# A change to a kernel

A Trainium2 kernel in raw Bass. Each change is traced through the code before it is run; then its result is given, and at the end why.

## The inputs

From the reference program:

~~~python
kernel_name = 'mk_conv_seq_d2_conv_nchw64_685f7f'
~~~

The reference program's inputs, by name, type and shape:

~~~text
x: float32 [32, 64, 56, 56]
L0_conv_W2: float32 [8, 8, 36]
L0_conv_b2: float32 [64]
L0_conv_W3: float32 [8, 8, 120]
L0_conv_b3: float32 [64]
L0_conv_beta2: float32 [1, 64, 1, 1]
L0_conv_beta3: float32 [1, 64, 1, 1]
L1_conv_w_inside: float32 [64, 64, 1, 1]
L1_conv_gamma1: float32 [64]
L1_conv_beta1: float32 [64]
L1_conv_mean1: float32 [64]
L1_conv_var1: float32 [64]
L1_conv_w_dw: float32 [64, 1, 3, 3]
L1_conv_gamma2: float32 [64]
L1_conv_beta2: float32 [64]
L1_conv_mean2: float32 [64]
L1_conv_var2: float32 [64]
~~~

## The kernel

This version passes the check below. Parts that the changes do not touch are left out, as marked.

~~~python
from contextlib import ExitStack
import numpy as np
import concourse.bass as bass
import concourse.mybir as mybir
F32 = mybir.dt.float32
F32R = mybir.dt.float32r
ALU = mybir.AluOpType
ACT = mybir.ActivationFunctionType
AX = mybir.AxisListType
C, H, W = 64, 56, 56
HW = H * W
G, CPG = 8, 8
EPS = 1e-5
NCH = 7
NX = 4
CH = HW // NCH
EARLY = 8
SPLIT_AT = 12
FOLD_AT = 24
FIRST = (slice(0, CH), slice(CH, 3 * CH), slice(3 * CH, HW))
NT = 25
HALF_KEYS = 24
PAIR = 2 * NT - 1
QC = 392
SC = 448
CT = HW // SC
NP = 3
SPARE = 1.6
WARM_FROM, WARM_SHARE, WARM_EACH = 400, 0.85, 175
GROUPS = [range(a, b) for a, b in ((0, 4), (4, 8), (8, 12), (12, 16), (16, 19), (19, 22), (22, 25))]
LAST_GROUPS = GROUPS[:-1] + [range(22, 24), range(24, 25)]
BATCHES = [range(0, 7), range(7, 13), range(13, 19), range(19, 25)]
RING = 10
HALF = 1536
POOL_OF = (2, 2, 2, 2, 2, 1, 0)
POOLED = [t for g, (r, m) in enumerate(zip(GROUPS, POOL_OF)) for t in (r[:m] if g else r[1:1 + m])]
POOLED_IN = 5
LAT = 60
HALO_LAST = (3, 4, 5, 6, 7, 8, 0, 1, 2)
LAST_ORDER = (3, 0, 2, 1)
TOP = 16
BELOW = ((16, 22), (22, 28))
HELPED = (6, 7, 8)
ZW = 400
SUM = -1
def base(n):
    return PAIR * (n // 2) + (NT - 1) * (n % 2)
def keys_of(n, t):
    return t if n % 2 == 0 else t - 1 if t else HALF_KEYS
def tiles_of(s):
    p, r = divmod(s, PAIR)
    return ([(2 * p, r)] if r < NT else []) + ([(2 * p + 1, r - NT + 1)] if r >= NT - 1 else [])
def groups(n, n_img):
    return LAST_GROUPS if n == n_img - 1 else GROUPS
def group_of(t):
    return next(g for g, r in enumerate(GROUPS) if t in r)
def piece(m):
    s, c = divmod(m, NP)
    cuts = ((0, 3, 6, 7), (0, 2, 5, 7), (0, 1, 4, 7))[s % 3]
    k, bank = divmod(CT * s + cuts[c], 3)
    return s, cuts[c], cuts[c + 1], k, bank
def chunks(k, total):
    return [divmod(i, CT) for i in range(3 * k, min(3 * k + 3, CT * total))]
def copies(k, total):
    s, j = divmod(min(3 * k + 3, CT * total) - 1, CT)
    return next(m for m in range(NP * s, NP * s + NP) if piece(m)[1] <= j < piece(m)[2]) + 1
def scored(s):
    return (CT * s + 2) // 3
def group_of(t):
    return next(g for g, r in enumerate(GROUPS) if t in r)
def batch_of(t):
    return next(b for b, r in enumerate(BATCHES) if t in r)
class Fill:
    def __init__(self, kind, n, i, j, first, last, n_img):
        self.kind, self.n, self.i, self.j, self.first, self.last = kind, n, i, j, first, last
        tiles = BATCHES[i] if kind == "g" else groups(n, n_img)[i] if kind == "o" else GROUPS[i]
        width = {"g": 1, "o": 2, "z": 4}[kind]
        tiles = [t for t in tiles if kind != "z" or t not in POOLED]
        if kind == "z" and i == POOLED_IN:
            tiles.append(SUM)
        self.units = [[(t, h) for h in range(width)] for t in tiles]
def plan(n_img):
# ... lines 83 to 85 left out
    for n in range(n_img):
# ... lines 87 to 89 left out
        for g, r in enumerate(groups(n, n_img)):
            o = [Fill("o", n, g, p, base(n) + r[-1], 0, n_img) for p in range(4)]
            z = [Fill("z", n, g, i, base(n) + GROUPS[g][-1], 0, n_img) for i in range(2)] if g < len(GROUPS) else []
            main += o[:2] + z + o[2:] if n == n_img - 1 and g == len(GROUPS) - 1 else o + z
    adds = [(n, t, h) for n in range(n_img) for t in POOLED for h in range(2)]
    conv = [(n, step) for n in range(n_img - 1) for step in range(20)]
# ... lines 96 to 101 left out
    n_s = n_m = n_nm = n_r = n_ev = n_a = 0
    cur, at, mode = None, 0, 0
    cols = {"S": 128, "g": 128, "o": 64, "z": 32}
    def units_at(f, after):
        t, h = f.units[after][0]
        return end_add.get((f.n, POOLED[-1], f.j), inf) + LAT if t == SUM else 0.0
    while n_a < 2 * total or main or cur is not None or n_ev < len(fills) or adds or conv:
        t_s = inf
        s_now = 3 * n_s // CT
        if n_s < n_buf:
            before = n_s - 2 if mode == 128 or 3 * n_s / CT - n_a / 2 < SPARE else n_s - 1
            t_s = max(tp, end_m.get(copies(before, total) - 1, inf) + LAT if before >= 0 else -inf)
        t_op, pick = inf, None
        if cur is not None:
            t_op = max(tp, units_at(fills[cur], at))
        else:
            k = len(fills)
            free = -inf if k < 2 else cleared.get(k - 2, inf) + LAT
            if pre and pre[0].last < s_now:
                pick = pre
            elif main and max(end_p2.get(main[0].first, inf) + LAT, free) <= tp:
                pick = main
            elif pre and pre[0].first < s_now:
                pick = pre
            elif main:
                pick = main
            if pick:
                f = pick[0]
                t_op = max(tp, free, 0 if f.kind == "g" else max(end_p2.get(f.first, inf) + LAT, units_at(f, 0)))
        best_p = min(t_s, t_op)
        t_a = inf
        if n_a < 2 * total:
            s, part = divmod(n_a, 2)
            if n_a == 0:
                t_a = max(ta, end_nm.get(0, inf) + LAT)
            elif n_a == 2 * total - 1:
                t_a = max(ta, end_r.get(total - 1, inf) + LAT)
            elif part == 1:
                t_a = max(ta, end_nm.get(s + 1, inf) + LAT)
            else:
                t_a = max(ta, end_r.get(s - 1, inf) + LAT)
        cv = []
        if n_m < NP * total and n_m // NP == n_nm:
            s = n_m // NP
            free = -inf
            if s >= RING:
                for m, u in tiles_of(s - RING):
                    free = max(free, group_end.get((m, group_of(u)), inf) + LAT)
                    if u in POOLED:
                        free = max(free, end_add.get((m, u, 1), inf) + LAT)
            cv.append((max(td, end_s.get(piece(n_m)[3], inf) + LAT, free), 2, "M"))
        elif n_nm < total:
            cv.append((max(td, end_m[NP * n_nm + NP - 1] + LAT), 0, "nm"))
        if n_r < total:
            cv.append((max(td, end_a.get(n_r, inf) + LAT), 1, "r"))
        if n_ev < len(fills) and n_ev in ended:
            cv.append((max(td, t_fill[n_ev] + LAT), 1.5, "ev"))
        best_v = min(cv) if cv else (inf, 9, "")
        cg = []
        if adds:
            n, t, h = adds[0]
            free = -inf
            if t == POOLED[0] and n:
                free = summed.get((n - 1, h), inf) + LAT
            cg.append((max(tg, end_p2.get(base(n) + t, inf) + LAT, free), 0, "add"))
        if conv:
            cg.append((max(tg, image_end.get(conv[0][0], inf) + 20000), 1, "conv"))
        best_g = min(cg) if cg else (inf, 9, "")
        now = min(best_p, t_a, best_v[0], best_g[0])
        if now == inf:
            raise ValueError("the plan is stuck")
        if t_a == now:
            ta = t_a + (2810 if n_a % 2 or n_a == 0 else 2893)
            if n_a == 0:
                end_a[0] = ta
            elif n_a == 2 * total - 1:
                end_p2[total - 1] = ta
            elif n_a % 2:
                end_a[n_a // 2 + 1] = ta
            else:
                end_p2[n_a // 2 - 1] = ta
            n_a += 1
        elif best_p == now:
            if main and main[0].first == GROUPS[0][-1] and main[0].j == 0 and best_p - tp > WARM_FROM:
                pe.append(("warm", int((best_p - tp) * WARM_SHARE / WARM_EACH), len(fills)))
            kind = "S" if t_s <= t_op else fills[cur].kind if cur is not None else pick[0].kind
            turn = 0 if cols[kind] == mode else 200 if kind == "S" else 140
            mode = cols[kind]
            if kind == "S":
                tp = t_s + sum(200 * len(tiles_of(s)) for s, _ in chunks(n_s, total)) + turn
# ... lines 192 to 194 left out
            else:
                if cur is None:
                    fills.append(pick.pop(0))
                    cur, at = len(fills) - 1, 0
                f = fills[cur]
                pe.append(("op", cur, at))
                tp = t_op + (224 if kind == "g" else 658) + turn
                t_fill[cur] = tp + 160
                at += 1
                if at == len(f.units):
                    ended[cur] = (3 * n_s - 1) // CT
                    if f.kind == "z" and f.j == 1:
                        group_end[f.n, f.i] = tp + 160
                    if f.kind == "z" and f.i == POOLED_IN:
                        summed[f.n, f.j] = tp + 160
                    cur = None
        elif best_v[0] == now:
            t, _, what = best_v
            if what == "M":
# ... lines 214 to 216 left out
                n_m += 1
            elif what == "nm":
                td = end_nm[n_nm] = t + 150
                dve.append(("nm", n_nm))
                n_nm += 1
            elif what == "r":
                td = end_r[n_r] = t + 160
                dve.append(("r", n_r))
                n_r += 1
            else:
                td = cleared[n_ev] = t + 560
                f = fills[n_ev]
                if f.kind == "z" and f.i == len(GROUPS) - 1 and f.j == 1:
                    image_end[f.n] = td
                dve.append(("ev", n_ev))
                n_ev += 1
        else:
            t, _, what = best_g
            if what == "add":
                n, t_, h = adds.pop(0)
                tg = end_add[n, t_, h] = t + (1700 if t_ == POOLED[0] else 3600)
                pool.append(("add", (n, t_), h))
            else:
                n, step = conv.pop(0)
                tg = t + (3600 if step == 0 or step % 2 and step > 1 else 1620)
                pool.append(("conv", n, step))
    return pe, dve, pool, fills, ended, max(tp, ta, td, tg)
def layer0(nc, ctx, memory, a, x, yd, hld, n_img):
    def sb(name, shape, dt=F32):
        return memory.enter_context(nc.sbuf_tensor("l0_" + name, shape, dt))
    def sem(name):
        return ctx.enter_context(nc.semaphore("l0_" + name))
    X2 = [sb(f"X2{i}", [128, HW]) for i in range(NX)]
    XH = [sb(f"XH{i}", [128, CH], F32R) for i in range(2)]
    XX = [sb(f"XX{i}", [128, CH], F32R) for i in range(4)]
    P2 = [sb(f"P2{i}", [128, 2, CH]) for i in range(3)]
    XB = [sb(f"XB{i}", [128, 4, CH]) for i in range(3)]
    U = [sb(f"U{i}", [128, 4, CH]) for i in range(3)]
    self_ = sb("self", [128, 3, 128])
    sel = sb("sel", [128, 3, 128], F32R)
    R = sb("R", [128, 32])
    vec = sb("vec", [128, 3])
    Mm = sb("Mm", [128, 128])
    W3 = sb("W3", [128, 2, 128])
    W2 = sb("W2", [128, 2, 128])
    W1 = sb("W1", [128, 2, 128])
    WT = sb("WT", [128, 2, 128])
    be3 = sb("be3", [128, 2, 128])
    be2 = sb("be2", [128, 2, 128])
    bias = sb("bias", [128, 4])
    bt = sb("bt", [128, 2])
    YO = [sb(f"YO{i}", [128, HW]) for i in range(2)]
    TH = sb("TH", [128, HW // 4])
    HO = [sb(f"HO{i}", [128, HW // 4], F32R) for i in range(2)]
    LO = [sb(f"LO{i}", [128, HW // 4], F32R) for i in range(2)]
    SEL = memory.enter_context(nc.psum_tensor("l0_SEL", [128, 2, 2, 512], F32))
    TY = [memory.enter_context(nc.psum_tensor(f"l0_TY{i}", [128, 512], F32)) for i in range(4)]
    s_vec = sem("vec")
    s_sel = sem("sel")
    s_w3 = sem("w3")
    s_w2 = sem("w2")
    s_mm = sem("mm")
    s_b = sem("b")
    s_l0 = [sem(f"lfirst{i}") for i in range(2)]
    s_ld = [sem(f"ld{i}") for i in range(NX)]
    s_st = [sem(f"st{i}") for i in range(2)]
    s_th = sem("th")
    s_hl = [sem(f"hl{i}") for i in range(2)]
    v_sel = sem("vsel")
    v_w = sem("vw")
    v_b = sem("vb")
    v_wt = sem("vwt")
    p_w = sem("pw")
    p_sel = sem("psel")
    p_t = sem("pt")
    p_y = sem("py")
    a_s = sem("as")
    g_m = sem("gm")
    g_x = sem("gx")
    g_h = sem("gh")
    v_t = sem("vt")
    NU = NCH * n_img
    def t_use(u, j):
        return 4 * u + j + max(0, u - 1)
    def y_use(u):
        return 4 * min(u + 2, NU) + u
    def cols(u):
        return slice((u % NCH) * CH, (u % NCH + 1) * CH)
    def stored(e):
        for n in range(max(0, n_img - 2), n_img):
            e.wait_ge(s_st[n % 2], 64 * (n // 2 + 1))
            e.wait_ge(s_hl[n % 2], 128 * (n // 2 + 1))
    def selected(e):
        e.wait_ge(a_s, 3 * NU)
    def multiplied(e):
        e.wait_ge(v_t, t_use(NU - 1, 3) + 1)
    def closed(e, last):
        e.wait_ge(v_t, y_use(NU - 1 if last else NU - 2) + 1)
    def sync(e, early, small):
        def load(n):
            if n >= NX:
                e.wait_ge(g_x, NCH * (n - NX + 1))
            for b in range(4):
                c = 32 * (b // 2)
                e.dma_start(X2[n % NX][32 * b:32 * b + 32, :], x[n, c:c + 32]).then_inc(s_ld[n % NX], 16)
        def load_first(part):
            w = FIRST[part]
            for b in range(4):
                c = 32 * (b // 2)
                e.dma_start(X2[0][32 * b:32 * b + 32, w], x[0, c:c + 32, w]).then_inc(s_l0[part] if part < 2 else s_ld[0], 16)
        def split_out(n):
            e.wait_ge(g_h, 2 * n + 2)
            for part, t in enumerate((HO[n % 2], LO[n % 2])):
                for j in range(4):
                    w = slice(HW // 4 * j, HW // 4 * (j + 1))
                    e.dma_start(hld[n, part, :, w], t[32 * j:32 * j + 32, :].bitcast(F32)).then_inc(s_hl[n % 2], 16)
        load_first(0)
        for k in range(2):
            e.dma_start(be3[64 * k:64 * k + 64, :, :].rearrange("p m c -> p (m c)"),
                        a["be3"][k].partition_broadcast(64)).then_inc(s_w3, 16)
        e.dma_start(W3[:, :, :], a["W3"]).then_inc(s_w3, 16)
        e.dma_start(W2[:, :, :], a["W2"]).then_inc(s_w2, 16)
        load_first(1)
        for dst, src in ((bias[:, :], a["bias"]), (R[:, :], a["R"])):
            e.dma_start(dst, src).then_inc(s_b, 16)
        load_first(2)
        small()
        for n in range(1, min(NX, n_img)):
            load(n)
        for n in range(n_img):
            e.wait_ge(v_t, y_use(NCH * n + NCH - 1) + 1)
            if n >= 1:
                e.wait_ge(g_h, 2 * n)
            for j in range(4):
                w = slice(HW // 4 * j, HW // 4 * (j + 1))
                for m in range(2):
                    e.dma_start(TH[32 * j + 16 * m:32 * j + 16 * m + 16, :], YO[n % 2][32 * m:32 * m + 16, w])\
                     .then_inc(s_th, 16)
            for m in range(4):
                e.dma_start(yd[n, 16 * m:16 * m + 16], YO[n % 2][32 * m:32 * m + 16, :]).then_inc(s_st[n % 2], 16)
            if n + NX < n_img:
                load(n + NX)
            if n >= 1:
                split_out(n - 1)
            if EARLY <= n < EARLY + 2 * len(early) and (n - EARLY) % 2 == 0:
                for i in range(2):
                    e.wait_ge(s_st[i], 64)
                    e.wait_ge(s_hl[i], 128)
                early[(n - EARLY) // 2]()
        split_out(n_img - 1)
        stored(e)
    def gpsimd(e):
        def masked(u):
            n = u // NCH
            if u in (0, 1):
                e.wait_ge(s_l0[u], 64)
            elif u % NCH == (3 if n == 0 else 0):
                e.wait_ge(s_ld[n % NX], 64 * (n // NX + 1))
            if u >= 2:
                e.wait_ge(g_x, u - 1)
            e.tensor_scalar(XH[u % 2][:, :], X2[n % NX][:, cols(u)], vec[:, 1:2], 0.0, ALU.mult, ALU.add)\
             .then_inc(g_m, 1)
        def parts(u):
            e.wait_ge(g_m, u + 1)
            if u >= 4:
                e.wait_ge(p_sel, 3 * (u - 3))
            e.tensor_tensor(XX[u % 4][:, :], X2[(u // NCH) % NX][:, cols(u)], XH[u % 2][:, :].bitcast(F32),
                            ALU.subtract).then_inc(g_x, 1)
        def split(n):
            e.wait_ge(s_th, 128 * (n + 1))
            if n >= 2:
                e.wait_ge(s_hl[n % 2], 128 * (n // 2))
            e.tensor_copy(HO[n % 2][:, :], TH[:, :]).then_inc(g_h, 1)
            e.wait_ge(g_h, 2 * n + 1)
            e.tensor_tensor(LO[n % 2][:, :], TH[:, :], HO[n % 2][:, :].bitcast(F32), ALU.subtract).then_inc(g_h, 1)
        e.wait_ge(s_vec, 16)
        masked(0)
        for u in range(NU):
            if u == 0:
                parts(0)
            if u + 1 < NU:
                masked(u + 1)
            if u:
                parts(u)
            n, r = divmod(u - SPLIT_AT, NCH)
            if r == 0 and n >= 0:
                split(n)
        for n in range(max(0, (NU - 1 - SPLIT_AT) // NCH + 1), n_img):
            split(n)
    def scalar(e, roots):
        e.dma_start(vec[:, :], a["vec"]).then_inc(s_vec, 16)
        e.dma_start(self_[:, :, :], a["sel"]).then_inc(s_sel, 16)
        for k in range(2):
            e.dma_start(be2[64 * k:64 * k + 64, :, :].rearrange("p m c -> p (m c)"),
                        a["be2"][k].partition_broadcast(64)).then_inc(s_w2, 16)
        for dst, src in ((Mm[:, :], a["Mm"]), (W1[:, :, :], a["W1"])):
            e.dma_start(dst, src).then_inc(s_mm, 16)
        e.wait_ge(s_vec, 16)
        roots(vec[0:65, 2:3], vec[:, 2:3])
        for u in range(NU):
            e.wait_ge(p_sel, 3 * u + 1)
            if u >= 3:
                e.wait_ge(p_t, 2 * (u - 2))
            e.activation(P2[u % 3][:, :, :], SEL[:, (3 * u) % 2, :, 0:CH], ACT.Square, bias=vec[:, 0:1])\
             .then_inc(a_s, 1)
            for k in range(2):
                e.wait_ge(p_sel, 3 * u + 2 + k)
                if u >= 3 and k == 0:
                    e.wait_ge(v_t, t_use(u - 3, 3) + 1)
                e.activation(XB[u % 3][:, k::2, :], SEL[:, (3 * u + 1 + k) % 2, :, 0:CH], ACT.Copy).then_inc(a_s, 1)
    def vector(e, fold, ahead_of_last):
        e.wait_ge(s_sel, 16)
        e.tensor_copy(sel[:, :, :], self_[:, :, :]).then_inc(v_sel, 1)
        e.wait_ge(s_w3, 48)
        e.scalar_tensor_tensor(out=W3[:, :, :], in0=W3[:, :, :], scalar=0.1, in1=be3[:, :, :], op0=ALU.mult, op1=ALU.mult)\
         .then_inc(v_w, 1)
        e.wait_ge(s_w2, 48)
        e.tensor_tensor(W2[:, :, :], W2[:, :, :], be2[:, :, :], ALU.mult).then_inc(v_w, 1)
        e.wait_ge(p_w, 1)
        e.tensor_copy(WT[:, :, :].rearrange("p m c -> p (m c)"), TY[0][:, 0:256]).then_inc(v_wt, 1)
        e.wait_ge(s_b, 32)
        e.scalar_tensor_tensor(out=bt[:, 1:2], in0=bias[:, 2:3], scalar=0.1, in1=bias[:, 3:4], op0=ALU.mult, op1=ALU.mult)\
         .then_inc(v_b, 1)
        e.wait_ge(v_wt, 1)
        e.wait_ge(v_b, 1)
        e.scalar_tensor_tensor(out=bt[:, 0:1], in0=bias[:, 0:1], scalar=bias[:, 1:2], in1=bt[:, 1:2], op0=ALU.mult, op1=ALU.add)\
         .then_inc(v_b, 1)
        e.wait_ge(v_b, 2)
        def outer(u, j):
            e.wait_ge(p_t, 2 * u + j // 2 + 1)
            e.wait_ge(a_s, 3 * u + 2 + j % 2)
            if u >= 3:
                e.wait_ge(p_y, u - 2)
            e.tensor_tensor(U[u % 3][:, j, :], TY[t_use(u, j) % 4][:, 0:CH], XB[u % 3][:, j, :], ALU.mult)\
             .then_inc(v_t, 1)
        def close(u):
            n = u // NCH
            e.wait_ge(p_y, u + 1)
            if u % NCH == 0 and n >= 2:
                e.wait_ge(s_st[n % 2], 64 * (n // 2))
                e.wait_ge(s_th, 128 * (n - 1))
            e.tensor_scalar(YO[n % 2][:, cols(u)], TY[y_use(u) % 4][:, 0:CH], bt[:, 0:1], None, ALU.add)\
             .then_inc(v_t, 1)
        for u in range(NU):
            for j in range(4):
                outer(u, j)
            if u >= 1:
                close(u - 1)
            if u >= FOLD_AT:
                fold(u - FOLD_AT)
        e.wait_ge(g_x, NU)
        ahead_of_last()
        close(NU - 1)
    def tensor(e, ahead_of_last):
        def select(u, s):
            i = 3 * u + s
            if s == 0:
                e.wait_ge(g_x, u + 1)
            if i >= 2:
                e.wait_ge(a_s, i - 1)
            for h in range(2):
                r = slice(64 * h, 64 * h + 64)
                ins = e.matmul(SEL[:, i % 2, h, 0:CH], sel[r, s, :], XX[u % 4][r, :], start=True, stop=True)
            ins.then_inc(p_sel, 1)
        def products(u, h):
            if h == 0:
                e.wait_ge(a_s, 3 * u + 1)
            k = t_use(u, 2 * h + 1)
            if k >= 4:
                e.wait_ge(v_t, k - 3)
            for j in range(2):
                r = slice(64 * j, 64 * j + 64)
                ins = e.matmul(TY[t_use(u, 2 * h + j) % 4][:, 0:CH], WT[r, h, :], P2[u % 3][r, h, :],
                               start=True, stop=True)
            ins.then_inc(p_t, 1)
        def sums(u):
            e.wait_ge(v_t, max(t_use(u, 3) + 1, y_use(u) - 3))
            for m in range(4):
                ins = e.matmul(TY[y_use(u) % 4][32 * m:32 * m + 32, 0:CH], R[:, :], U[u % 3][:, m, :],
                               start=True, stop=True)
            ins.then_inc(p_y, 1)
        e.wait_ge(s_mm, 32)
        e.matmul(TY[0][:, 0:256], Mm[:, :], W1[:, :, :].rearrange("p m c -> p (m c)"), start=True, stop=False)
        e.wait_ge(v_sel, 1)
        select(0, 0)
        select(0, 1)
        e.wait_ge(v_w, 1)
        e.matmul(TY[0][:, 0:256], Mm[:, :], W3[:, :, :].rearrange("p m c -> p (m c)"), start=False, stop=False)
        e.wait_ge(v_w, 2)
        e.matmul(TY[0][:, 0:256], Mm[:, :], W2[:, :, :].rearrange("p m c -> p (m c)"), start=False, stop=True)\
         .then_inc(p_w, 1)
        select(0, 2)
        e.wait_ge(s_b, 32)
        e.wait_ge(v_wt, 1)
        for u in range(NU):
            ahead = u + 1 < NU
            if ahead and u:
                select(u + 1, 0)
            products(u, 0)
            if u == 0:
                select(1, 0)
            if ahead:
                select(u + 1, 1)
            products(u, 1)
            if ahead:
                select(u + 1, 2)
            if u >= 1:
                sums(u - 1)
        selected(e)
        ahead_of_last()
        sums(NU - 1)
    return sync, gpsimd, scalar, vector, tensor, stored, multiplied, closed
def build(nc, a, out, n_img):
    x = a["x"].rearrange("n c h w -> n c (h w)")
    out = out.rearrange("n c h w -> n c (h w)")
    yd = nc.dram_tensor("yd", (n_img, C, HW), F32, kind="Internal").ap()
    hld = nc.dram_tensor("hld", (n_img, 2, 32, HW), F32, kind="Internal").ap()
# ... lines 534 to 537 left out
    with ctx:
        def sb(name, shape, dt=F32):
            return ctx.enter_context(nc.sbuf_tensor("at_" + name, shape, dt))
        def sem(name):
            return ctx.enter_context(nc.semaphore("at_" + name))
        THM = [sb(f"THM{i}", [128, HW], F32R) for i in range(2)]
        THS = sb("THS", [128, 2 * HALF], F32R)
        THL = sb("THL", [128, 2, 128], F32R)
        YT = [sb(f"YT{i}", [65, 896]) for i in range(2)]
        GT = [sb(f"GT{i}", [128, NT, C]) for i in range(2)]
        ZC = sb("ZC", [98, 32])
        MX = sb("MX", [128, 4, NP])
        NM = sb("NM", [128, 4])
        ZS = sb("ZS", [128, 4])
        RZ = sb("RZ", [128, 4])
        ones = sb("ones", [128, 3, 32])
        WG = sb("WG", [65, C])
# ... lines 555 to 559 left out
        with memory:
            l0_sync, l0_gpsimd, l0_scalar, l0_vector, l0_tensor, l0_stored, l0_multiplied, l0_closed = layer0(
                nc, ctx, memory, a, x, yd, hld, n_img)
        ring = sb("ring", [128, RING, HW])
        ACC = sb("ACC", [128, 4, QC])
        ZACC = sb("ZACC", [128, 2, ZW])
        OUTB = sb("OUTB", [128, HW // 2])
        CIN = sb("CIN", [128, 30, 58])
        ZB = sb("ZB", [128, 30, 56])
        ZP = sb("ZP", [128, HW])
        last = n_img - 1
        OUTL = GT[1 - last % 2][:, :, :].rearrange("p t c -> p (t c)")[:, 0:HW // 2]
        CINL = ZP[:, 0:30 * 58].rearrange("p (r w) -> p r w", w=58)
        taps = ring[:, (total - RING) % RING, 0:9 * 128].rearrange("p (v c) -> p v c", c=128)
        ZT = ring[:, (total - RING) % RING, 9 * 128:9 * 128 + 2 * ZW]
        helped = [ring[:, (total - RING + 1 + k // 2) % RING, HW // 2 * (k % 2):HW // 2 * (k % 2 + 1)].rearrange("p (r w) -> p r w", w=W)
                  for k in range(len(HELPED))]
        spread = THL[:, :, :].bitcast(F32).rearrange("p i (k c) -> p (i k) c", c=64)
        PS = ctx.enter_context(nc.psum_tensor("at_S", [128, 2, 3, 512], F32))
        AV = [ctx.enter_context(nc.psum_tensor(f"at_AV{i}", [128, 512], F32)) for i in range(2)]
        att = nc.dram_tensor("att", (2, C, HW), F32, kind="Internal").ap()
        zd = nc.dram_tensor("zd", (2, HW), F32, kind="Internal").ap()
        rzd = nc.dram_tensor("rzd", (2, HW), F32, kind="Internal").ap()
# ... lines 583 to 625 left out
        def added(n, t, h):
            return 2 * (len(POOLED) * n + POOLED.index(t)) + h + 1
        def ready_at(n):
            return ended[index["o" if n == last else "z", n, len(groups(n, n_img)) - 1, 3 if n == last else 1]]
        def yt_of(k):
            if k in (2, 3):
                return THM[1][0:65, 896 * (k - 2):896 * (k - 1)].bitcast(F32)
            return YT[k % 2][:, :]
        def last_store(e, h):
            for done, lo, hi in ((1, 0, W * TOP), (3, W * TOP, HW // 2)):
                e.wait_ge(v_fin, done)
                e.dma_start(out[last, :, HW // 2 * h + lo:HW // 2 * h + hi], OUTL[64 * h:64 * h + 64, lo:hi])\
                 .then_inc(s_out, 16)
        @block.sync
        def _(e):
            def thm(n):
                if n >= 2:
                    e.wait_ge(pe_s, scored(base(n - 2) + NT))
                elif n == 1:
                    e.wait_ge(pe_f, index["g", 0, 3, 0] + 1)
                for blk in range(4):
                    e.dma_start(THM[n % 2][32 * blk:32 * blk + 32, :].bitcast(F32), hld[n, blk % 2]).then_inc(s_thm[n % 2], 16)
            def ths(n, h):
                lo, hi = (0, HALF) if h == 0 else (HALF, 2 * HALF)
                if n >= 1:
                    e.wait_ge(pe_s, scored(base(n - 1) + (n - 1) % 2 + (12 if h == 0 else 24)))
                for blk in range(4):
                    e.dma_start(THS[32 * blk:32 * blk + 32, lo:hi].bitcast(F32), hld[n, blk // 2, :, lo:hi])\
                     .then_inc(s_ths[h], 16)
            def thl(n):
                if n >= 2:
                    e.wait_ge(pe_s, scored(PAIR * (n // 2 - 1) + NT))
                i = n % 2
                for blk in range(4):
                    e.dma_start(THL[32 * blk:32 * blk + 32, i, 64 * i:64 * i + 64].bitcast(F32),
                                hld[n, blk // 2, :, 2 * HALF:]).then_inc(s_thl, 16)
            def yt(n, b):
                k = 4 * n + b
                if k >= 4:
                    k_ = k - 2 if k >= 6 else k - 4
                    e.wait_ge(pe_f, index["g", k_ // 4, k_ % 4, 0] + 1)
                r = BATCHES[b]
                lo, hi = 128 * r[0], min(128 * (r[-1] + 1), HW)
                e.dma_start(yt_of(k)[0:64, 0:hi - lo], yd[n, :, lo:hi]).then_inc(s_yt[k % 2], 16)
            def acc_out(n, kind, i):
                e.wait_ge(v_ev, index[kind, n, len(GROUPS) - 1, i] + 1)
                if kind == "o":
                    for h in range(2):
                        q = 4 * h + i
                        e.dma_start(att[n % 2, :, QC * q:QC * q + QC], ACC[64 * h:64 * h + 64, i, :])\
                         .then_inc(s_acc, 16)
                else:
                    for j in range(4):
                        q = 4 * i + j
                        e.dma_start(zd[n % 2, QC * q:QC * q + QC].rearrange("(o q) -> o q", o=1),
                                    ZACC[32 * j:32 * j + 1, i, 0:QC]).then_inc(s_acc, 16)
            def z_in(n):
                e.wait_ge(s_acc, 256 * (n + 1))
                e.dma_start(ZC[:, :], zd[n % 2].rearrange("(p f) -> p f", f=32)).then_inc(s_zc, 16)
            def z_out(n):
                e.wait_ge(v_rc, n + 1)
                e.dma_start(rzd[n % 2].rearrange("(p f) -> p f", f=32), ZC[:, :]).then_inc(s_rz, 16)
            def conv_in(n):
                if n == 0:
                    e.wait_ge(g_ms, 9)
                else:
                    e.wait_ge(g_done, n)
                halves = [(slice(64 * h, 64 * h + 64), *((0, 29, 1) if h == 0 else (27, 56, 0)), h) for h in range(2)]
                for p, r0, r1, d0, h in halves:
                    e.dma_start(CIN[p, d0:d0 + 29, 1:57],
# ... lines 696 to 702 left out
                for p, r0, r1, d0, h in halves:
                    e.dma_start(OUTB[p, :], yd[n, :, HW // 2 * h:HW // 2 * (h + 1)]).then_inc(s_ob, 16)
            def store(n):
                e.wait_ge(g_done, n + 1)
                for h in range(2):
                    e.dma_start(out[n, :, HW // 2 * h:HW // 2 * (h + 1)], OUTB[64 * h:64 * h + 64, :])\
                     .then_inc(s_out, 16)
            def last_in():
                if last:
                    e.wait_ge(pe_f, index["o", last - 1, len(GROUPS) - 1, 3] + 1)
                for h in range(2):
                    e.dma_start(OUTL[64 * h:64 * h + 64, :], yd[last, :, HW // 2 * h:HW // 2 * (h + 1)]).then_inc(s_ol, 16)
            def last_taps():
                e.wait_ge(pe_f, index["z", last, group_of(NT - RING), 1] + 1)
                if NT - RING in POOLED:
                    e.wait_ge(g_add, added(last, NT - RING, 1))
                e.dma_start(taps, a["taps"]).then_inc(s_tap, 16)
            def last_out():
                e.wait_ge(v_bd, 5)
                e.wait_ge(v_sc, 2)
                e.dma_start(CINL[0:64, 29, 1:57], CINL[64:128, 1, 1:57]).then_inc(s_halo, 16)
                e.dma_start(CINL[64:128, 0, 1:57], CINL[0:64, 28, 1:57]).then_inc(s_halo, 16)
                last_store(e, 0)
# ... lines 726 to 750 left out
            def first_keys(h):
                for blk in range(2 * h, 2 * h + 2):
                    e.dma_start(THM[0][32 * blk:32 * blk + 32, :].bitcast(F32), hld[0, blk % 2]).then_inc(s_thm[0], 16)
            def shared_keys():
                e.wait_ge(g_ms, 7)
                for n in range(2):
                    thl(n)
            def first_y(h):
                e.wait_ge(g_yt, 3)
                for b in range(2 * h, 2 * h + 2):
                    yt(0, b)
            early = [lambda: first_keys(0), lambda: first_keys(1), lambda: ths(0, 0), lambda: ths(0, 1),
                     shared_keys, lambda: first_y(0), lambda: first_y(1)]
            def small():
                for dst, src in ((bn1[0:64, 4, :], a["wg"]), (w9[:, :], a["w9"])):
                    e.dma_start(dst, src).then_inc(s_c, 16)
# ... lines 767 to 771 left out
        def _(e):
# ... lines 773 to 775 left out
            for i in range(2):
                used, rest = (slice(64 * i, 64 * i + 64), slice(64 - 64 * i, 128 - 64 * i))
                e.memset(ones[used, 1 + i, :], 1.0).then_inc(g_ms, 1)
                e.memset(GT[i][rest, HALF_KEYS, :], 0.0).then_inc(g_ms, 1)
# ... lines 780 to 791 left out
            k = [0]
            def link(ins):
                ins.then_inc(g_w, 1)
                k[0] += 1
                e.wait_ge(g_w, k[0])
            O3 = OUTB[:, :].rearrange("p (r w) -> p r w", w=W)
            T3 = ZB[:, 1:29, :]
            def add(n, t, h):
                s = base(n) + t
                v = ring[:, s % RING, HW // 2 * h:HW // 2 * (h + 1)]
                z = ZP[:, HW // 2 * h:HW // 2 * (h + 1)]
                e.wait_ge(a_p2, s + 1)
                if n == last and t == POOLED[0] and h == 0:
                    if n:
                        e.wait_ge(pe_s, scored(base(n - 1) + NT))
# ... lines 807 to 815 left out
                else:
                    e.wait_ge(g_add, added(n, t, h) - 2)
                    e.tensor_tensor(z, z, v, ALU.add).then_inc(g_add, 1)
            def convolve(n, step):
                v, part = divmod(step - 2, 2)
                i, j = divmod(v, 3)
                if step == 0:
                    e.wait_ge(s_ep, 64 * (n + 1))
                    link(e.tensor_tensor(CIN[:, :, 1:57], CIN[:, :, 1:57], ZB[:, :, :], ALU.mult))
                elif step == 1:
                    e.wait_ge(s_ob, 32 * (n + 1))
                    link(e.tensor_scalar(OUTB[:, :], OUTB[:, :], 1.0, bq[:, 4:5], ALU.mult, ALU.add))
                elif part == 0:
                    if n == last - 1 and v in HELPED:
                        return
                    link(e.tensor_scalar(T3, CIN[:, i:i + 28, j:j + 56], w9[:, v:v + 1], 0.0, ALU.mult, ALU.add))
                else:
                    term = T3
                    if n == last - 1 and v in HELPED:
                        e.wait_ge(a_cv, HELPED.index(v) + 1)
                        term = helped[HELPED.index(v)]
                    if v < 8:
                        link(e.tensor_tensor(O3, O3, term, ALU.add))
                    else:
                        e.tensor_tensor(O3, O3, term, ALU.add).then_inc(g_done, 1)
            e.wait_ge(v_wt, 1)
            for what, n, i in pool_order:
                if what == "add":
                    add(*n, i)
                else:
                    convolve(n, i)
        @block.scalar
        def _(e):
            def roots(eps1, eps2):
                for dst, src in ((bn1[:, 0:4, :].rearrange("p a c -> p (a c)"), a["bn1"].partition_broadcast(65)),
                                 (bn2[:, 0:4], a["bn2"])):
                    e.dma_start(dst, src).then_inc(s_bn, 16)
                e.wait_ge(s_bn, 32)
                e.activation(bn1[:, 3, :], bn1[:, 3, :], ACT.Sqrt, bias=eps1).then_inc(a_sq, 1)
                e.activation(bn2[:, 3:4], bn2[:, 3:4], ACT.Sqrt, bias=eps2).then_inc(a_sq, 1)
            l0_scalar(e, roots)
            def first(s):
                i = s % 4
                e.wait_ge(v_nm, s + 1)
                if s >= 4:
                    e.wait_ge(v_r, s - 3)
                v = ring[:, s % RING, :]
                e.activation(v, v, ACT.Exp, bias=NM[:, i:i + 1], accum_out=ZS[:, i:i + 1]).then_inc(a_p1, 1)
            def second(s):
                i = s % 4
                e.wait_ge(v_r, s + 1)
                v = ring[:, s % RING, :]
                e.activation(v, v, ACT.Exp, scale=RZ[:, i:i + 1]).then_inc(a_p2, 1)
            for s in range(total + 1):
                if s < total:
                    first(s)
                if s >= 1:
                    second(s - 1)
# ... lines 874 to 879 left out
            for k, v in enumerate(HELPED):
                i, j = divmod(v, 3)
                e.activation(helped[k], CIN[:, i:i + 28, j:j + 56], ACT.Identity, scale=w9[:, v:v + 1]).then_inc(a_cv, 1)
            e.wait_ge(s_ol, 32)
# ... lines 884 to 886 left out
        def _(e):
            def fold(i):
                if i == 0:
                    e.wait_ge(a_sq, 2)
                    e.wait_ge(s_bn, 32)
                    e.wait_ge(s_c, 32)
                    e.reciprocal(bn1[:, 3, :], bn1[:, 3, :]).then_inc(v_w, 1)
                elif i == 4:
                    e.wait_ge(v_w, 1)
                    e.tensor_tensor(bn1[:, 0, :], bn1[:, 0, :], bn1[:, 3, :], ALU.mult).then_inc(v_w, 1)
                elif i == 8:
                    e.wait_ge(v_w, 2)
                    e.tensor_tensor(bn1[:, 2, :], bn1[:, 2, :], bn1[:, 0, :], ALU.mult).then_inc(v_w, 1)
                elif i == 12:
                    e.tensor_tensor(WG[0:64, :], bn1[0:64, 4, :], bn1[0:64, 0, :], ALU.mult).then_inc(v_w, 1)
                elif i == 16:
                    e.wait_ge(v_w, 3)
                    e.tensor_tensor(WG[64:65, :], bn1[64:65, 1, :], bn1[64:65, 2, :], ALU.subtract).then_inc(v_w, 1)
                elif i == 20:
                    e.reciprocal(bq[:, 0:1], bn2[:, 3:4]).then_inc(v_w, 1)
                elif i == 24:
                    e.wait_ge(v_w, 6)
                    e.tensor_tensor(bq[:, 1:2], bn2[:, 0:1], bq[:, 0:1], ALU.mult).then_inc(v_w, 1)
                elif i == 28:
                    e.wait_ge(v_w, 7)
                    e.tensor_tensor(bq[:, 2:3], bn2[:, 2:3], bq[:, 1:2], ALU.mult).then_inc(v_w, 1)
                elif i == 32:
                    e.wait_ge(v_w, 8)
                    e.tensor_tensor(bq[:, 4:5], bn2[:, 1:2], bq[:, 2:3], ALU.subtract).then_inc(v_w, 1)
                elif i == 36:
                    e.tensor_scalar(bq[:, 3:4], bq[:, 1:2], float(W) / float(H), None, ALU.mult).then_inc(v_w, 1)
                elif i == 40:
                    e.wait_ge(v_w, 10)
                    e.tensor_scalar(w9[:, :], w9[:, :], bq[:, 3:4], None, ALU.mult).then_inc(v_wt, 1)
            def copy(m):
                s, a_, b, k, bank = piece(m)
# ... lines 923 to 934 left out
            def negmax(s):
                i = s % 4
                e.wait_ge(v_m, NP * (s + 1))
                if s >= 4:
                    e.wait_ge(a_p1, s - 3)
                e.tensor_reduce(NM[:, i:i + 1], MX[:, i, :], axis=AX.X, op=ALU.max, negate=True)\
                 .then_inc(v_nm, 1)
            def recip(s):
                i = s % 4
                e.wait_ge(a_p1, s + 1)
                if s >= 4:
                    e.wait_ge(a_p2, s - 3)
                e.reciprocal(RZ[:, i:i + 1], ZS[:, i:i + 1]).then_inc(v_r, 1)
            def shares(n):
                e.wait_ge(s_zc, 16 * (n + 1))
                e.reciprocal(ZC[:, :], ZC[:, :]).then_inc(v_rc, 1)
            def last_shares():
                rows = ZACC[:, :, :].rearrange("p i q -> p (i q)")
                e.wait_ge(pe_f, index["z", last, group_of(NT - RING), 1] + 1)
                if NT - RING in POOLED:
                    e.wait_ge(g_add, added(last, NT - RING, 1))
                e.wait_ge(v_ev, index["z", last, len(GROUPS) - 1, 1] + 1)
                e.wait_ge(v_bd, 5)
                e.transpose(ZT, rows).then_inc(v_lz, 1)
                e.wait_ge(v_lz, 1)
                e.reciprocal(ZT[:, 0:2 * ZW:32], ZT[:, 0:2 * ZW:32]).then_inc(v_lz, 1)
                e.wait_ge(v_lz, 2)
                e.transpose(rows, ZT).then_inc(v_lz, 1)
            def last_prepare():
                for i in range(2):
                    e.memset(ZACC[:, i, QC:ZW], 1.0).then_inc(v_bd, 1)
                e.wait_ge(pe_f, index["z", last, POOLED_IN, 1] + 1)
                for r in (CINL[:, 0, :], CINL[:, 29, :], CINL[:, 1:29, 0:58:57]):
                    e.memset(r, 0.0).then_inc(v_bd, 1)
            def last_rows():
                e.wait_ge(v_ev, len(fills))
                for i, k_ in enumerate(LAST_ORDER):
                    e.wait_ge(pe_b, i + 1)
                    e.tensor_tensor(CINL[:, 1 + 7 * k_:8 + 7 * k_, 1:57],
                                    PS[:, i // 3, i % 3, 0:QC].rearrange("p (r w) -> p r w", w=W),
                                    ACC[:, k_, :].rearrange("p (r w) -> p r w", w=W), ALU.mult).then_inc(v_sc, 1)
                e.wait_ge(v_bd, 5)
                e.wait_ge(v_sc, 4)
                e.wait_ge(a_ol, 1)
                O3 = OUTL.rearrange("p (r w) -> p r w", w=W)
                for k_, v in enumerate(HALO_LAST):
# ... lines 981 to 985 left out
                    if k_ < 8:
                        ins.then_inc(v_tap, 1)
                        e.wait_ge(v_tap, k_ + 1)
                    else:
                        ins.then_inc(v_fin, 1)
                for c, (r0, r1) in enumerate(BELOW):
                    e.wait_ge(pe_c, c + 1)
                    e.scalar_tensor_tensor(out=O3[:, r0:r1, :], in0=AV[c][:, 0:W * (r1 - r0)].rearrange("p (r w) -> p r w", w=W),
                                           scalar=bq[:, 3:4], in1=O3[:, r0:r1, :], op0=ALU.mult, op1=ALU.add).then_inc(v_fin, 1)
            def evacuate(f):
                fl, src = fills[f], AV[f % 2]
# ... lines 997 to 1016 left out
                else:
# ... lines 1018 to 1024 left out
                    else:
                        ins = e.tensor_tensor(v, src[:, 0:QC], v, ALU.add)
                ins.then_inc(v_ev, 1)
            def first_tile():
                for m in range(NP):
                    copy(m)
                negmax(0)
# ... lines 1032 to 1045 left out
        def _(e):
            def scores(k):
                if k >= 2:
                    e.wait_ge(v_m, copies(k - 2, total))
                for bank, (s, j) in enumerate(chunks(k, total)):
# ... lines 1051 to 1059 left out
                    for i, (n, t) in enumerate(of):
                        q = 128 * keys_of(n, t)
                        own = THS[:, q:q + 128] if len(of) == 1 else THL[:, i, :]
                        ins = e.matmul(PS[:, k % 2, bank, 0:SC], own, THM[n % 2][:, SC * j:SC * j + SC],
                                       start=(i == 0), stop=(i == len(of) - 1))
                ins.then_inc(pe_s, 1)
            def warm(k, f):
                if f >= 2:
                    e.wait_ge(v_ev, f - 1)
                else:
                    l0_closed(e, f == 1)
                o = ones[:, :, :].rearrange("p i c -> p (i c)")
                for _ in range(k):
                    e.matmul(AV[f % 2][0:96, 0:96], o, o, start=True, stop=True)
            def unit(f, i):
# ... lines 1075 to 1079 left out
                if i == 0:
# ... lines 1081 to 1087 left out
                    else:
                        e.wait_ge(a_p2, fl.first + 1)
                        e.wait_ge(v_ev, index["g", fl.n, 3, 0] + 1)
                slot = (base(fl.n) + t) % RING
# ... lines 1092 to 1108 left out
                if i == len(fl.units) - 1:
                    ins.then_inc(pe_f, 1)
            l0_tensor(e, lambda: scores(0))
            l0_multiplied(e)
# ... lines 1113 to 1126 left out
            for i, k in enumerate(LAST_ORDER):
                for h in range(2):
                    ins = e.matmul(PS[64 * h:64 * h + 64, i // 3, i % 3, 0:QC], spread[:, k, :], ZACC[:, h, 0:QC],
                                   start=True, stop=True)
                ins.then_inc(pe_b, 1)
            e.wait_ge(s_tap, 16)
            e.wait_ge(v_ev, len(fills))
            e.wait_ge(v_bd, 5)
            e.wait_ge(v_sc, 3)
            for c, (r0, r1) in enumerate(BELOW):
                for v in range(9):
# ... lines 1138 to 1140 left out
                    ins = e.matmul(AV[c][:, 0:W * (r1 - r0)], taps[:, v, :], CINL[:, r0 + i:r1 + i, j:j + 56],
                                   start=(v == 0), stop=(v == 8))
                ins.then_inc(pe_c, 1)
def tables():
    pairs = [(i, j) for i in range(8) for j in range(i, 8) if i // 4 == j // 4]
    one = len(pairs) + 8
    sel = np.zeros((128, 3, 128), np.float32)
    vec = np.zeros((128, 3), np.float32)
# ... lines 1149 to 1179 left out
def lay_out(inputs):
# ... lines 1181 to 1196 left out
    def rows(v):
        return np.repeat(v, 8).reshape(2, 2, 128).transpose(1, 0, 2).reshape(2, 256)
    def gapped(v):
        return np.concatenate([np.asarray(v).reshape(4, 16), np.zeros((4, 16), f)], 1).reshape(128)
    beta2, beta3 = (np.asarray(inputs[k]).reshape(C) for k in ("L0_conv_beta2", "L0_conv_beta3"))
    bias = np.stack([gapped(inputs["L0_conv_b2"]), gapped(beta2), gapped(inputs["L0_conv_b3"]), gapped(beta3)], 1)
    vec = {k: np.asarray(inputs["L1_conv_" + k]) for k in
           ("gamma1", "beta1", "mean1", "var1", "gamma2", "beta2", "mean2", "var2")}
    bn2 = np.stack([np.tile(vec[k], 2) for k in ("gamma2", "beta2", "mean2", "var2")], 1)
# ... lines 1206 to 1215 left out
def program(nc, arrays):
    a = {}
    for name, v in arrays.items():
        a[name] = nc.dram_tensor(f"in_{name}", v.shape, mybir.dt.from_np(v.dtype), kind="ExternalInput").ap()
    n_img = arrays["x"].shape[0]
    out = nc.dram_tensor("out_0", (n_img, C, H, W), F32, kind="ExternalOutput").ap()
    build(nc, a, out, n_img)
def kernel(**inputs):
    import concourse.bacc as bacc
    from concourse.bass_utils import run_bass_kernel_spmd
    arrays = {k: np.ascontiguousarray(v) for k, v in lay_out(inputs).items()}
    nc = bacc.Bacc("TRN2", target_bir_lowering=False, num_devices=1, dynamic_dma_scratch_size=1024)
    program(nc, arrays)
    r = run_bass_kernel_spmd(nc, [{f"in_{k}": v for k, v in arrays.items()}], core_ids=[0])
    return r.results[0]["out_0"]
~~~

## The check

Each version is built for the chip and then run in the instruction-level simulator with its race detector on. The run must end, and the outputs must be finite and agree with the reference within bounds. A version can fail by a data race, a semaphore race, a deadlock, NaN or inf, wrong values, a read of memory that it has not written, or a refusal by the build. The simulator fills memory that was never written with NaN and refuses most reads of bytes that still belong to an earlier tile.

## Change 1, to the kernel above

~~~diff
--- before.py
+++ after.py
@@ -11,13 +11,24 @@
 HW = H * W
 G, CPG = 8, 8
 EPS = 1e-5
-NCH = 7
-NX = 4
-CH = HW // NCH
+CH = 512
+NX = 3
 EARLY = 8
-SPLIT_AT = 12
+SPLIT_LATE = 5
 FOLD_AT = 24
 FIRST = (slice(0, CH), slice(CH, 3 * CH), slice(3 * CH, HW))
+def pieces(u):
+    c = CH * u
+    n, lo = divmod(c, HW)
+    hi = min(lo + CH, HW)
+    first = [(n, lo, hi, 0)]
+    return first if hi - lo == CH else first + [(n + 1, 0, CH - hi + lo, hi - lo)]
+def pieces_to(u):
+    return u + 1 + CH * (u + 1) // HW - (CH * (u + 1) % HW == 0)
+def last_step(n):
+    return (HW * (n + 1) - 1) // CH
+def read_to(n):
+    return pieces_to(last_step(n)) - (len(pieces(last_step(n))) - 1)
 NT = 25
 HALF_KEYS = 24
 PAIR = 2 * NT - 1
@@ -295,13 +306,11 @@
     g_x = sem("gx")
     g_h = sem("gh")
     v_t = sem("vt")
-    NU = NCH * n_img
+    NU = HW * n_img // CH
     def t_use(u, j):
         return 4 * u + j + max(0, u - 1)
     def y_use(u):
         return 4 * min(u + 2, NU) + u
-    def cols(u):
-        return slice((u % NCH) * CH, (u % NCH + 1) * CH)
     def stored(e):
         for n in range(max(0, n_img - 2), n_img):
             e.wait_ge(s_st[n % 2], 64 * (n // 2 + 1))
@@ -315,7 +324,7 @@
     def sync(e, early, small):
         def load(n):
             if n >= NX:
-                e.wait_ge(g_x, NCH * (n - NX + 1))
+                e.wait_ge(g_x, read_to(n - NX))
             for b in range(4):
                 c = 32 * (b // 2)
                 e.dma_start(X2[n % NX][32 * b:32 * b + 32, :], x[n, c:c + 32]).then_inc(s_ld[n % NX], 16)
@@ -344,7 +353,7 @@
         for n in range(1, min(NX, n_img)):
             load(n)
         for n in range(n_img):
-            e.wait_ge(v_t, y_use(NCH * n + NCH - 1) + 1)
+            e.wait_ge(v_t, y_use(last_step(n)) + 1)
             if n >= 1:
                 e.wait_ge(g_h, 2 * n)
             for j in range(4):
@@ -367,21 +376,23 @@
         stored(e)
     def gpsimd(e):
         def masked(u):
-            n = u // NCH
-            if u in (0, 1):
-                e.wait_ge(s_l0[u], 64)
-            elif u % NCH == (3 if n == 0 else 0):
-                e.wait_ge(s_ld[n % NX], 64 * (n // NX + 1))
             if u >= 2:
-                e.wait_ge(g_x, u - 1)
-            e.tensor_scalar(XH[u % 2][:, :], X2[n % NX][:, cols(u)], vec[:, 1:2], 0.0, ALU.mult, ALU.add)\
-             .then_inc(g_m, 1)
+                e.wait_ge(g_x, pieces_to(u - 2))
+            for n, lo, hi, at in pieces(u):
+                if u in (0, 1):
+                    e.wait_ge(s_l0[u], 64)
+                elif lo == 0 or u == 3:
+                    e.wait_ge(s_ld[n % NX], 64 * (n // NX + 1))
+                e.tensor_scalar(XH[u % 2][:, at:at + hi - lo], X2[n % NX][:, lo:hi], vec[:, 1:2], 0.0, ALU.mult, ALU.add)\
+                 .then_inc(g_m, 1)
         def parts(u):
-            e.wait_ge(g_m, u + 1)
+            e.wait_ge(g_m, pieces_to(u))
             if u >= 4:
                 e.wait_ge(p_sel, 3 * (u - 3))
-            e.tensor_tensor(XX[u % 4][:, :], X2[(u // NCH) % NX][:, cols(u)], XH[u % 2][:, :].bitcast(F32),
-                            ALU.subtract).then_inc(g_x, 1)
+            for n, lo, hi, at in pieces(u):
+                w = slice(at, at + hi - lo)
+                e.tensor_tensor(XX[u % 4][:, w], X2[n % NX][:, lo:hi], XH[u % 2][:, w].bitcast(F32),
+                                ALU.subtract).then_inc(g_x, 1)
         def split(n):
             e.wait_ge(s_th, 128 * (n + 1))
             if n >= 2:
@@ -398,11 +409,12 @@
                 masked(u + 1)
             if u:
                 parts(u)
-            n, r = divmod(u - SPLIT_AT, NCH)
-            if r == 0 and n >= 0:
+            for n in range(n_img):
+                if u == last_step(n) + SPLIT_LATE:
+                    split(n)
+        for n in range(n_img):
+            if NU <= last_step(n) + SPLIT_LATE:
                 split(n)
-        for n in range(max(0, (NU - 1 - SPLIT_AT) // NCH + 1), n_img):
-            split(n)
     def scalar(e, roots):
         e.dma_start(vec[:, :], a["vec"]).then_inc(s_vec, 16)
         e.dma_start(self_[:, :, :], a["sel"]).then_inc(s_sel, 16)
@@ -450,13 +462,13 @@
             e.tensor_tensor(U[u % 3][:, j, :], TY[t_use(u, j) % 4][:, 0:CH], XB[u % 3][:, j, :], ALU.mult)\
              .then_inc(v_t, 1)
         def close(u):
-            n = u // NCH
             e.wait_ge(p_y, u + 1)
-            if u % NCH == 0 and n >= 2:
-                e.wait_ge(s_st[n % 2], 64 * (n // 2))
-                e.wait_ge(s_th, 128 * (n - 1))
-            e.tensor_scalar(YO[n % 2][:, cols(u)], TY[y_use(u) % 4][:, 0:CH], bt[:, 0:1], None, ALU.add)\
-             .then_inc(v_t, 1)
+            for n, lo, hi, at in pieces(u):
+                if lo == 0 and n >= 2:
+                    e.wait_ge(s_st[n % 2], 64 * (n // 2))
+                    e.wait_ge(s_th, 128 * (n - 1))
+                ins = e.tensor_scalar(YO[n % 2][:, lo:hi], TY[y_use(u) % 4][:, at:at + hi - lo], bt[:, 0:1], None, ALU.add)
+            ins.then_inc(v_t, 1)
         for u in range(NU):
             for j in range(4):
                 outer(u, j)
@@ -464,14 +476,14 @@
                 close(u - 1)
             if u >= FOLD_AT:
                 fold(u - FOLD_AT)
-        e.wait_ge(g_x, NU)
+        e.wait_ge(g_x, pieces_to(NU - 1))
         ahead_of_last()
         close(NU - 1)
     def tensor(e, ahead_of_last):
         def select(u, s):
             i = 3 * u + s
             if s == 0:
-                e.wait_ge(g_x, u + 1)
+                e.wait_ge(g_x, pieces_to(u))
             if i >= 2:
                 e.wait_ge(a_s, i - 1)
             for h in range(2):
~~~

### Trace

1. The hunks in order.
 - Constants: CH goes 448 to 512, NX 4 to 3, NCH and SPLIT_AT go, and FIRST follows CH. New helpers are `pieces`, `pieces_to`, `last_step`, `read_to`.
 - `NU = HW * n_img // CH`; `cols(u)` inside `layer0` is removed.
 - sync: `load` waits `g_x` for `read_to(n - NX)`; the output loop waits `v_t` for `y_use(last_step(n)) + 1`.
 - gpsimd: `masked` and `parts` loop over pieces with one increment of `g_m` or `g_x` per piece; the placement of `split` is rewritten.
 - vector: `close` loops over pieces with one `v_t` increment; the wait ahead of `ahead_of_last()` becomes `pieces_to(NU - 1)`.
 - tensor: `select` waits `g_x` for `pieces_to(u)`.

2. Space. XH, XX, P2, XB, U grow by 512 + 1024 + 1536 + 3072 + 3072 = 9216 bytes per partition. X2 loses one tile of 12544 bytes. The net is 3328 bytes fewer, so space is no fault.

3. PSUM shapes. `SEL[:, i % 2, h, 0:CH]` and `TY[...][:, 0:CH]` now cover 512 fp32, which is 2 KiB. The Trainium skill's PSUM page allows one matmul output of up to 512 fp32 in one bank, and the tensors were already declared 512 wide. Legal.

4. Image count. `EARLY = 8` with seven entries in `early` uses n = 8, 10, ..., 20, and these load THM, THS, THL and the first YT. The kernel therefore needs n_img of at least 21. 512 steps tile 3136-column images evenly every 8 images (49 steps); n_img = 32 would give NU = 196. Whatever the exact value, NU exceeds 100.

5. First loads. FIRST becomes 0:512, 512:1536, 1536:3136. Step 0 waits `s_l0[0]`, step 1 waits `s_l0[1]`, step 2 (1024:1536) is covered by the same load, and step 3 waits `s_ld[0]` at 64. Step 6 has pieces (0, 3072, 3136, 0) and (1, 0, 448, 64); the second has lo == 0 and waits `s_ld[1]`. Covered.

6. `close` with two pieces. At u = 6 two tensor_scalar instructions write YO[0] and YO[1], and only the second increments `v_t`. Does that increment cover the first? The skill calls VectorE's queue strict FIFO, and the two writes are independent of each other. The one increment keeps `y_use` counting right: every step still adds five to `v_t`. No failure is shown by this, though finish order is not spelled out separately for that engine.

7. `pieces_to` by hand against what `pieces` issues. The formula is `u + 1 + CH * (u + 1) // HW - (CH * (u + 1) % HW == 0)`.
 - u = 5: 6 + 0 - 0 = 6; issued 6.
 - u = 6: 3584 // 3136 = 1, so 7 + 1 = 8; issued 8.
 - u = 48: 25088 = 8 * 3136 exactly, so 49 + 8 - 1 = 56. Issued: 49 steps plus crossings of images 1 to 7, which is 56. Step 48 is c = 24576, n = 7, lo = 2624, hi = 3136, width 512, one piece. Equal.
 - u = 49: 25600 // 3136 = 8, remainder 512, so 50 + 8 - 0 = 58. Issued: step 49 is c = 25088, n = 8, lo = 0, hi = 512, one piece, so 56 + 1 = 57.
 The image boundary at 25088 coincides with a step boundary and splits nothing. The subtraction discounts it only for the step that ends there; from u = 49 onward the formula is one too high.

8. Does the surplus matter, or does issue order hide it? The gpsimd loop is `masked(u + 1)` and then `parts(u)`.
 - Iteration u = 48: `masked(49)` waits `g_x` for pieces_to(47). 48 * 512 = 24576 gives 48 + 7 = 55, and parts(0..47) have given 55. `g_m` reaches 57. `parts(48)` waits `g_m` for 56 and raises `g_x` to 56.
 - Iteration u = 49: `masked(50)` waits `g_x` for pieces_to(48) = 56; met. Step 50 (25600, one piece) raises `g_m` to 58. `parts(49)` waits `g_m` for 58; met, because the mask of step 50 was issued ahead of it. `g_x` becomes 57.
 - Iteration u = 50: `masked(51)` runs `e.wait_ge(g_x, pieces_to(u - 2))` with pieces_to(49) = 58. `g_x` is 57.

9. Can anything else raise `g_x` to 58? The only `.then_inc(g_x, 1)` in the printed code is in `parts`. The next one is `parts(50)`, which stands after `masked(51)` in the same gpsimd program. The queue stops on a value that only its own later instruction could supply. The `split` calls between raise `g_h`, not `g_x`. Lines left out belong to plan, attention and host code, and `g_x` is local to `layer0` and not returned. The stall is certain.

10. The tensor side has the same fault: `select(49, 0)` waits `g_x` for 58 and also stops, with 57 already given. Scalar then waits on `p_sel`, vector on `p_t`, and sync on `v_t` for image 7's last step: last_step(7) = 48, whose `close(48)` is issued in iteration 49, behind `outer(49, j)`, which needs products of step 49. All engines halt.

11. Remaining places. `read_to(0)` = pieces_to(6) - 1 = 7, which counts step 6's first piece, image 0's last; right for the early images. `read_to(7)` = 56, also right. The final vector wait `pieces_to(NU - 1)` at NU = 196 is 196 + 32 - 1 = 227, while 196 + 28 = 224 pieces are issued, a second unmet wait. With NU = 196, `y_use` mod 4 for the last two steps stays 2 and 3, matching `l0_closed` for AV0 and AV1.

12. Overlays. The ring now overlaps XH, XX and P2 in slot 3 instead of X2[3]. Slot 0 is still X2[0], and slot 3's copies follow score matmuls that come after all selects and products on the in-order tensor queue. These bytes are reached only after layer 0, so the stall comes first.

13. Weighing. Earlier than step 51 no unordered access is shown: XH reuse waits the count for step u - 2, exact until then, and XX reuse waits `p_sel`. The single `v_t` increment in `close` is the only earlier soft point. The certain failure is gpsimd waiting for `g_x` of 58 with 57 possible, on every schedule. The forecast is a hang.

Verdict before the run: it deadlocks (chance of passing: 3 in 100).

### Result

The version deadlocked.

~~~text
DeadlockException: Deadlock detected!
simulate(): machine quiescent with 6 timeline(s) still parked — deadlock:
  Core 0: PL waits for an instruction of its own.
  Core 0: PL is stuck at I-3398 (TensorScalarPtr, kernel.py:386): l0_gx (Sem126) is 57 and must be >= 58. PL I-3401 (TensorTensor, kernel.py:394) would add 1, but comes 2 instructions after this wait, on the same engine; 166 more instructions would add to it.
  Core 0: DVE is stuck at I-14117 (EventSemaphore, just before kernel.py:462): l0_pt (Sem122) is 96 and must be >= 97. PE I-32558 (Matmult, kernel.py:501) would add 1, but comes 5 instructions after I-32552, where PE is stuck; 295 more instructions would add to it.
  Core 0: PE is stuck at I-32552 (EventSemaphore, just before kernel.py:491): l0_gx (Sem126) is 57 and must be >= 58. PL I-3401 (TensorTensor, kernel.py:394) would add 1, but comes 2 instructions after I-3398, where PL is stuck; 166 more instructions would add to it.
  Core 0: SP is stuck at I-267 (EventSemaphore, just before kernel.py:362): l0_vt (Sem128) is 239 and must be >= 249. DVE I-14118 (TensorTensor, kernel.py:462) would add 1, but comes 1 instruction after I-14117, where DVE is stuck; 740 more instructions would add to it.
  Core 0: ACT is stuck at I-8112 (EventSemaphore, just before kernel.py:432): l0_psel (Sem121) is 147 and must be >= 148. PE I-32554 (Matmult, kernel.py:491) would add 1, but comes 2 instructions after I-32552, where PE is stuck; 440 more instructions would add to it.
~~~

## Trying a fix

Step 7 found it: `pieces_to(49)` gives 58 where 57 pieces are issued. Step 8 places it at `masked(51)`: l0_gx is 57, must be >= 58, and I-3401 sits behind I-3398. The count must follow `pieces` exactly, which also mends step 11's final wait.

~~~diff
--- before.py
+++ after.py
@@ -25,5 +25,5 @@
     return first if hi - lo == CH else first + [(n + 1, 0, CH - hi + lo, hi - lo)]
 def pieces_to(u):
-    return u + 1 + CH * (u + 1) // HW - (CH * (u + 1) % HW == 0)
+    return sum(len(pieces(v)) for v in range(u + 1))
 def last_step(n):
     return (HW * (n + 1) - 1) // CH
~~~

Every `g_x` and `g_m` threshold now equals what `masked` and `parts` issue: 57 at step 49, 224 at the last step of 32 images, and 56 from `read_to(7)`. No instruction, semaphore or buffer is added. The remaining risk is what the stall hid: the ring, ACC, ZACC and CIN now lie 3328 bytes differently against YO, TH and the split buffers, behind waits that are partly left out. Those likely wait for all stores. Chance of passing: 81 in 100.

The patched version passed the check.

The run confirms the exact piece count: the kernel ran to its end and passed, so the later aligned boundaries and the shifted overlays showed no further fault in it, though it was not run on a chip. The patch cures the fault, adds no order and keeps all of the change. The same helper serves `read_to` and the final vector wait, so no other place needs mending. The forecast's "likely wait for all stores" is a guess at left-out lines.

## Why change 1 failed

The deciding rule comes from the code and the message: a wait above every increment that can precede it never ends. Before the change each step made one increment of `g_x`, so the plain `g_x` waits for `u - 1` and `u + 1` were exact. A chip would hang too; the Trainium skill's page on hangs lists unsatisfiable semaphore waits as a cause (not run).

The trace in hindsight. The forecast of a deadlock was right. Steps 7 to 9 decided it. One clause of step 7 is false: "from u = 49 onward the formula is one too high" holds only up to u = 97. From u = 98 it is two too high (99 + 16 = 115 against 113), and the surplus grows by one after each aligned boundary, which is why step 11 finds 227 against 224. The forecast needs only u = 49, so it is not affected.

Step 10 does not name where vector stops: it is `outer(48, 0)`, whose `p_t` threshold is 2 * 48 + 1 = 97. The 166 remaining adds settle step 4's open image count: 57 + 1 + 166 = 224 pieces, so NU is 196 with 32 images.

Step 11's second unmet wait was not reached; the patched version computes 224 there. The single `v_t` increment of step 6 stands in the patched version, which passed. Step 12 rests on the allocator and left-out lines. Its "only after layer 0" is not shown: `ahead_of_last()` stands before `close(NU - 1)` in `vector`, and what is passed for it there is on a left-out line.

To carry over. When a fixed semaphore step becomes a closed-form count of pieces, compare it with the increments actually issued just after, not only at, the first place where the two tilings align, because a correction applied only at the aligned step is lost from the next one on.
